# Conditioned linear attention block with layer norms, modulated SiLU and residual output

A Trainium2 kernel in raw Bass, and a series of changes to it. Each change is traced through the code, then its result is given.

The kernel handles two batches of sixteen 128-token tiles, each 512 wide, that the sync queue loads into the eight-slot ring `x_in` and, for the residual, into the three-slot ring `res`. The Scalar engine normalises tiles and takes exponentials. The tensor engine transposes and multiplies, with operands split into high and low float32r parts, and the Vector engine and Pool form the low parts, maxima, statistics and residual sums. For each batch, keys and masked inputs build a state over all tokens. Queries then read that state, the result is normalised, scaled, passed through SiLU, projected and added to the residual, with the output work of batch 0 laid beside the input work of batch 1. Every engine has its own instruction stream, and only named semaphores with cumulative counts order one stream against another.

## The inputs

The reference program's inputs, by name, type and shape:

~~~text
x: float32 [2, 2048, 512]
cond_2048: float32 [2, 1024]
mask_BxSx1_fk1: float32 [2, 2048, 1]
L0_cond_ln_w: float32 [512]
L0_cond_ln_b: float32 [512]
L0_cond_Wq: float32 [512, 512]
L0_cond_bq: float32 [512]
L0_cond_Wk: float32 [512, 512]
L0_cond_bk: float32 [512]
L0_cond_Wv: float32 [512, 512]
L0_cond_bv: float32 [512]
L0_cond_W_emb: float32 [1024, 1024]
L0_cond_b_emb: float32 [1024]
L0_cond_ln2_w: float32 [512]
L0_cond_ln2_b: float32 [512]
L0_cond_W_out: float32 [512, 512]
L0_cond_b_out: float32 [512]
~~~

## The kernel

This version passes the check below. Parts that the changes do not touch are left out, as marked.

~~~python
from contextlib import ExitStack
import concourse.bass as bass
from concourse import mybir
F32 = mybir.dt.float32
F32R = mybir.dt.float32r
U32 = mybir.dt.uint32
I32 = mybir.dt.int32
ALU = mybir.AluOpType
ACT = mybir.ActivationFunctionType
AX_X = mybir.AxisListType.X
P = 128
EPS = 1e-5
MASK_PENALTY = 1e6
RSQRT_SEED = 0x5F3759DF
def cond_linear_attention(nc, x, cond, mask, ln_w, ln_b, wq, bq, wk, bk, wv, bv, w_emb, b_emb,
                          ln2_w, ln2_b, w_out, b_out, out):
    B, S, D = x.shape
    TE = cond.shape[1]
    DH = 64
    NB = D // P
    NT = 4
    T = S // P
    NTE = TE // P
    H = D // DH
    YW = P + 2
    YS = 2 * P
    XR = 8
    YR = 6
    SR = T
    RR = 3
    HI, LO = 3, 2
    assert NB == 4 and H == 8 and B == 2 and NTE == 8 and T == 16
    x_tok = x.rearrange("b (n p) d -> p (b n) d", p=P)
    out_tok = out.rearrange("b (n p) d -> p (b n) d", p=P)
    LNW, LNB, LN2W, LN2B, BEMB = 0, NB, 2 * NB, 3 * NB, 4 * NB
    COND = BEMB + 2 * NB
    MASK = COND + B * NTE
    ROWS = MASK + B * T
    FIRST = LN2W
    XC = [[(0, 2), (2, 6), (6, 10), (10, 14), (14, 16)]] * 2
    YC = [[(0, 4), (4, 8), (8, 12), (12, 14), (14, 16)], [(0, 2), (2, 4), (4, 6), (6, 9), (9, 12), (12, 14), (14, 16)]]
    HT = 12
    YF = 8
    LATE = 2
    def nth_chunk(chunks, b, n):
        return sum(len(chunks[k]) for k in range(b)) + next(i for i, (_, e) in enumerate(chunks[b]) if n < e) + 1
    with ExitStack() as ctx:
        def sb(name, shape, dt=F32):
            return ctx.enter_context(nc.sbuf_tensor(name, shape, dt))
        def sem(name):
            return ctx.enter_context(nc.semaphore(name))
        ps = ctx.enter_context(nc.psum_tensor("ps", [P, 8, 512], F32))
        KB, QB, TB, OB, ZB, YB, YTB = 0, 1, 2, 3, 4, 5, 7
# ... lines 54 to 116 left out
        def u_of(m):
            if m >= T:
                return yt_bank(m)
            return u[:] if m < HT or m % 2 == 0 else y[:, 4, :]
        def th_of(m):
            if m >= T:
                return (th, u)[m % 2][:]
            return th[:] if m < HT or m % 2 == 0 else y[:, 5, :]
        def o_bank(m):
            return ps[:, OB if m < HT or m % 2 else ZB, :]
        def z_bank(m):
            return ps[:, YTB if m == 1 else ZB, :]
        def masked_by_act(n):
            return n >= 3 and n % 2 == 1
        def flat(t):
            return t.rearrange("p f c -> p (f c)")
        wk_raw, wq_raw, wo_raw = y[:, 0:4], kf[:, 4:8], eq[:, 6:10]
        bias_part, bv_all = kf[:, 15, :], kf[:, 14, :]
        wemb = [eq[:, 10 + t, :] for t in range(4)] + [kf[:, 10 + t, :] for t in range(4)] + \
            [y[:, 4, :], y[:, 5, :], res[:, 0, :], res[:, 1, :], res[:, 2, :], flat(eqT[:, 0]), flat(eqT[:, 1]), u[:]]
        emb_rows = [th[:], flat(eqT[:, 0])]
        ln_rows = eq[0:FIRST, 15, 0:P]
        vec_rows = eq[0:ROWS - FIRST, 15, P:2 * P]
        semb = eq[:, 15, 2 * P:4 * P].rearrange("p (t c) -> p t c", t=NTE)
        names = """table_ok ln_in vec_in wk_in0 wk_in1 wq_in wv_in wo_in bk_in bq_in bias_in ident0 ident_ok part_ok ones_ok pick_ok
            vec_ps cols_ok lnbw_ok kb_ps bq_part bq_copy bq_ps bv_part bv_copy bv_ps bk_ok bq_ok row_ok
            wk_hi_ok wk_lo_ok wq_hi_ok wq_lo_ok wv_ok wo_hi_ok wo_lo_ok
            sig_ok semb_step semb_ok emb_ps emb_ok embT_ps embc_ok ab_step att0 wemb_in0 wemb_in1
            pen_ok xstat x_norm xm_ok z_ok zm_act zT_ps zT_hi_ok zT_lo_ok
            k_ps k_sum k_max q_ps q_sum q_max q_shift q_exp kmT_ps kcol_ok kmax_ps
            k_shift k_exp ek_hi_ok ek_lo_ok zm_ok zm_hi_ok zm_lo_ok g_ps g_done gT_a gT_d den_sum den_ok
            att_ps den_ps rz_ok att_step
            eqT_ps eqT_ok eqT1_ps eqT1_ok y_ps y_rec y_ok ystat y_norm y_mom y_step yn_ok yn_late ynT_ps u_ok th_ok h_ok h_hi_ok h_lo_ok
            o_ps o_ok res_b""".split()
        s = {n: sem(n) for n in names}
        x_pair = [sem(f"x_pair{j}") for j in range(XR // 2)]
        res_in = [sem(f"res_in{t}") for t in range(RR)]
        stored = [sem(f"stored{t}") for t in range(RR)]
        def blk(t, n):
            return t[:, n * P:(n + 1) * P]
        def nth_masked(b, n, by_act):
            mine = [k for k in range(T) if masked_by_act(k) == by_act]
            return b * len(mine) + mine.index(n) + 1
        def x_use(b, state, n):
            k = 2 * T * b + T * state + n
            return k % XR, x_pair[k // 2 % (XR // 2)], 16 * (k // XR + 1)
        block = ctx.enter_context(nc.Block())
        @block.sync
        def _(sp):
            def load_x(b, state, n):
                at, landed, _ = x_use(b, state, n)
                sp.dma_start(x_in[:, at:at + 2, :], x_tok[:, T * b + n:T * b + n + 2, :]).then_inc(landed, 16)
            def load_res(m):
                sp.dma_start(res[:, m % RR, :], x_tok[:, m, :]).then_inc(res_in[m % RR], 16)
            def store(m):
                sp.wait_ge(s["o_ok"], m + 1)
                sp.dma_start(out_tok[:, m, :], res[:, m % RR, :]).then_inc(stored[m % RR], 16)
            def refill(m):
                if m >= 0 and m + RR < B * T:
                    sp.wait_ge(stored[m % RR], 16 * (m // RR + 1))
                    load_res(m + RR)
            def spread(v, to, done):
                sp.dma_start(to, v.rearrange("(o d) -> o d", o=1).broadcast_to([P, D])).then_inc(s[done], 16)
            load_x(0, 0, 0)
            for v, at in ((ln2_w, LN2W), (ln2_b, LN2B), (b_emb, BEMB)):
# ... lines 182 to 229 left out
            for t in range(RR):
                sp.wait_ge(stored[t], 16 * ((B * T - t + RR - 1) // RR))
        @block.scalar
        def _(act):
# ... lines 234 to 242 left out
            act.dma_start(wq_raw, wq.rearrange("(c p) n -> p c n", p=P)).then_inc(s["wq_in"], 16)
            def normalise_x(b, n):
                at, _, _ = x_use(b, 0, n)
                act.wait_ge(s["x_norm"], nth_chunk(XC, b, n))
                act.activation(x_in[:, at, :], x_in[:, at, :], ACT.Identity, bias=x_shift[:, n:n + 1],
                               scale=x_r[:, n:n + 1]).then_inc(s["z_ok"], 1)
            def zT_high(b, n):
                m = T * b + n
                act.wait_ge(s["zT_ps"], m + 1)
                if m >= 2:
                    act.wait_ge(s["q_ps"], m - 1)
                copy(flat(zT_hi[:, n % 2]), z_bank(m), "zT_hi_ok")
            def exp_q(b, n):
                act.wait_ge(s["q_shift"], T * b + n + 1)
                if b:
                    act.wait_ge(s["eqT_ps"], n + 1)
                elif 6 <= n < 6 + NB:
                    act.wait_ge(s["wo_lo_ok"], n - 5)
                act.activation(eq[:, n, :], qs[:], ACT.Exp).then_inc(s["q_exp"], 1)
            def exp_k(b, n):
                act.wait_ge(s["k_shift"], T * b + n + 1)
                act.activation(kf[:, n, :], kf[:, n, :], ACT.Exp).then_inc(s["k_exp"], 1)
            def place_free(b, n):
                if n >= HI:
                    act.wait_ge(s["g_ps"], T * b + n - HI + 1)
                elif b and n == HI - 1:
                    act.wait_ge(s["o_ps"], HT)
# ... lines 270 to 273 left out
            def zm_high(b, n):
# ... lines 275 to 281 left out
                else:
                    act.wait_ge(s["zm_ok"], nth_masked(b, n, False))
                place_free(b, n)
                copy(zm_hi[:, n % HI, :], x_in[:, at, :], "zm_hi_ok")
            def state_steps(b, last=lambda n: None):
                for n in range(T):
                    if n + 2 < T:
                        exp_k(b, n + 2)
                        zm_high(b, n + 2)
                        ek_high(b, n + 2)
                    last(n)
                for j in (0, 2):
                    act.wait_ge(s["g_done"], (NB - 1) * b + j + 1)
                    copy(gT[:, j, :], ps[:, j, :], "gT_a")
# ... lines 296 to 303 left out
            def turned_q_in_place(n):
                act.wait_ge(s["eqT1_ps"], n + 1)
                copy(eq[:, n, :], ps[:, TB if n < T - 1 else KB, :], "eqT1_ok")
            def normalise_y(m):
                act.wait_ge(s["y_norm"], nth_chunk(YC, m // T, m % T))
                act.activation(y_of(m), y_of(m), ACT.Identity, bias=y_shift[:, m % SR:m % SR + 1],
                               scale=y_r[:, m % SR:m % SR + 1]).then_inc(s["yn_ok"], 1)
# ... lines 311 to 323 left out
            def h_high(m):
                act.wait_ge(s["h_ok"], m + 1)
                if m in (HT, HT + 1):
                    act.wait_ge(s["q_ps"], 2 * T + m - HT - 1)
                elif m in (HT + 2, HT + 3):
                    act.wait_ge(s["k_ps"], 2 * T)
                elif m >= 2:
                    act.wait_ge(s["o_ps"], m - 1 if m < HT else m - 3)
                copy(h_hi(m), th_of(m), "h_hi_ok")
# ... lines 333 to 393 left out
            for t in range(T):
                if t + 1 < T:
                    zT_high(1, t + 1)
                if t + 1 < T:
                    turned_q(t + 1)
                if t >= NT:
                    normalise_y(t - NT)
                if t >= 5:
                    h_high(t - 5)
                if t:
                    exp_q(1, t - 1)
                if t < NT:
                    normalise_x(1, t + 2)
                if t >= 2:
                    turned_q_in_place(t - 2)
                if t == T - 1:
                    normalise_y(HT)
                if NT <= t < T - 2:
                    normalise_x(1, t + 2)
                if t >= NT:
                    scale_shift(t - NT)
            h_high(HT - 1)
            zm_high(1, 0)
            normalise_y(HT + 1)
            exp_k(1, 0)
            ek_high(1, 0)
            scale_shift(HT)
# ... lines 421 to 426 left out
            def last_outputs(n):
                if n == 2:
                    h_high(HT + 1)
                if n == 7:
                    normalise_y(HT + 2)
                    normalise_y(HT + 3)
                if n == 9:
                    scale_shift(HT + 2)
                if n == 11:
                    h_high(HT + 2)
# ... lines 437 to 455 left out
        def _(pool):
            pool.memset(ident[:], 0.0).then_inc(s["ident0"], 1)
            pool.wait_ge(s["ident0"], 1)
            pool.affine_select(out=ident[:], in_=ident[:], compare_op=ALU.not_equal, fill=1.0, base=0,
                               pattern=[[-1, P]], channel_multiplier=1).then_inc(s["ident_ok"], 1)
            def q_shift(b, n):
                pool.wait_ge(s["q_max"], T * b + n + 1)
                q_heads = qs[:].rearrange("p (h d) -> p h d", h=H)
                pool.tensor_tensor(q_heads, q_heads, qmax[:].unsqueeze(2).broadcast_to([P, H, DH]),
                                   ALU.subtract).then_inc(s["q_shift"], 1)
            def h_low(m):
                pool.wait_ge(s["h_hi_ok"], m + 1)
                if 2 <= m < HT:
                    pool.wait_ge(s["o_ps"], m - 1)
                elif m >= T:
                    pool.wait_ge(s["o_ps"], m - 3)
                pool.tensor_tensor(h_lo(m), th_of(m), h_hi(m).bitcast(F32), ALU.subtract).then_inc(s["h_lo_ok"], 1)
            def add_bias(m):
                pool.wait_ge(res_in[m % RR], 16 * (m // RR + 1))
                pool.tensor_tensor(res[:, m % RR, :], res[:, m % RR, :], bo_all[:], ALU.add).then_inc(s["res_b"], 1)
            steps_done = [0]
            def y_root(m):
# ... lines 478 to 482 left out
                def step(ins):
                    steps_done[0] += 1
                    ins.then_inc(s["y_step"], 1)
                    pool.wait_ge(s["y_step"], steps_done[0])
                pool.wait_ge(s["y_mom"], c - len(YC[0]) + 1)
                root, r = st["y"][:, of].bitcast(F32), y_r[:, tiles]
                for k in range(3):
                    step(pool.tensor_tensor(st["b"][:, of], st["v"][:, of], root, ALU.mult))
                    step(pool.tensor_tensor(st["a"][:, of], st["b"][:, of], root, ALU.mult))
                    step(pool.tensor_scalar(st["b"][:, of], st["a"][:, of], -0.5, 1.5, ALU.mult, ALU.add))
                    step(pool.tensor_tensor(r, st["b"][:, of], root, ALU.mult))
                    root = r
                step(pool.tensor_tensor(st["a"][:, of], st["mv"][:, of, 0], r, ALU.mult))
                pool.tensor_scalar(y_shift[:, tiles], st["a"][:, of], -1.0, None, ALU.mult).then_inc(s["y_norm"], 1)
            for n in range(T):
                if 2 <= n < 2 + NB:
                    f = n - 2
                    pool.wait_ge(s["wo_hi_ok"], f + 1)
                    pool.tensor_tensor(wo_lo[:, f, :], wo_raw[:, f, :], wo_hi[:, f, :].bitcast(F32),
                                       ALU.subtract).then_inc(s["wo_lo_ok"], 1)
            pool.wait_ge(s["bias_in"], 32)
            for t in range(T):
                if t >= 5:
                    h_low(t - 5)
                    add_bias(t - 5)
# ... lines 508 to 526 left out
        def _(dve):
            def carry():
                dve.memset(go[:], 0.0)
            steps_of = {"xstat": 0, "ystat": 0}
# ... lines 531 to 575 left out
            def x_masked(b, c):
                first, end = XC[b][c]
                of = slice(first, end)
                m = cols[:, MASK + T * b + first:MASK + T * b + end]
                dve.wait_ge(s["x_norm"], nth_chunk(XC, b, first))
                dve.tensor_tensor(xm_r[:, of], x_r[:, of], m, ALU.mult).then_inc(s["xm_ok"], 1)
                dve.scalar_tensor_tensor(out=xm_shift[:, of], in0=x_shift[:, of], scalar=1.0, in1=m,
                                         op0=ALU.add, op1=ALU.mult).then_inc(s["xm_ok"], 1)
            def x_part(b, n):
                c, t = n // NT + 2, n % NT
                first, end = XC[b][min(c, len(XC[b]) - 1)]
                if c < len(XC[b]):
                    if t < (end - first) // 2:
                        x_tile_stats(b, first + 2 * t)
                        x_tile_stats(b, first + 2 * t + 1)
                    elif t == 3 and b:
                        x_masked(b, c)
            def x_part_end(b, n):
                if n // NT + 2 < len(XC[b]):
                    x_finish(b, n // NT + 2, ((), (0,), (1, 2), (3,))[n % NT])
            def zT_low(b, n):
                dve.wait_ge(s["zT_hi_ok"], T * b + n + 1)
                dve.tensor_tensor(flat(zT_lo[:, n % 2]), z_bank(T * b + n), flat(zT_hi[:, n % 2]).bitcast(F32),
                                  ALU.subtract).then_inc(s["zT_lo_ok"], 1)
            def k_tile(b, n):
                m = T * b + n
                dve.wait_ge(s["k_ps"], m + 1)
                dve.scalar_tensor_tensor(out=kf[:, n, :], in0=ps[:, OB if m == 1 else KB, :], scalar=pen[:, m:m + 1],
                                         in1=bk_all[:], op0=ALU.add, op1=ALU.add).then_inc(s["k_sum"], 1)
                if n:
                    dve.wait_ge(s["k_sum"], m + 1)
                    if n > 1:
                        dve.wait_ge(s["k_max"], (T - 1) * b + n - 1)
                    dve.tensor_tensor(km[:], kf[:, 0, :] if n == 1 else km[:], kf[:, n, :],
                                      ALU.max).then_inc(s["k_max"], 1)
            def q_add(b, n):
                m = T * b + n
                dve.wait_ge(s["q_ps"], m + 1)
                if m:
                    dve.wait_ge(s["q_exp"], m)
                dve.tensor_tensor(qs[:], ps[:, TB if m == 1 else QB, :], bq_all[:], ALU.add).then_inc(s["q_sum"], 1)
            def q_top(b, n):
                m = T * b + n
                dve.wait_ge(s["q_sum"], m + 1)
                q_heads = qs[:].rearrange("p (h d) -> p h d", h=H)
                dve.tensor_reduce(qmax[:], q_heads, AX_X, ALU.max).then_inc(s["q_max"], 1)
                if b == 0:
                    dve.wait_ge(s["q_max"], m + 1)
                    dve.tensor_tensor(q_heads, q_heads, qmax[:].unsqueeze(2).broadcast_to([P, H, DH]),
                                      ALU.subtract).then_inc(s["q_shift"], 1)
            def keys_top(b):
                dve.wait_ge(s["kmT_ps"], b + 1)
                dve.tensor_reduce(kcol[:], ps[:, YB, :].rearrange("p (j c) -> p j c", j=NB), AX_X,
                                  ALU.max).then_inc(s["kcol_ok"], 1)
            def masked_z(b, n):
                at, landed, value = x_use(b, 1, n)
                dve.wait_ge(landed, value)
                dve.wait_ge(s["xm_ok"], 2 * nth_chunk(XC, b, n))
                dve.tensor_scalar(x_in[:, at, :], x_in[:, at, :], xm_r[:, n:n + 1], xm_shift[:, n:n + 1],
                                  ALU.mult, ALU.add).then_inc(s["zm_ok"], 1)
            def place_free(b, n):
                if n >= LO:
                    dve.wait_ge(s["g_ps"], T * b + n - LO + 1)
                elif b and n == LO - 1:
                    dve.wait_ge(s["o_ps"], HT)
            def zm_low(b, n):
                at, _, _ = x_use(b, 1, n)
                dve.wait_ge(s["zm_hi_ok"], T * b + n + 1)
                place_free(b, n)
                dve.tensor_tensor(zm_lo[:, n % LO, :], x_in[:, at, :], zm_hi[:, n % HI, :].bitcast(F32),
                                  ALU.subtract).then_inc(s["zm_lo_ok"], 1)
            def k_less_max(b, n):
                dve.wait_ge(s["kmax_ps"], b + 1)
                dve.tensor_tensor(kf[:, n, :], kf[:, n, :], ps[:, YB + 1, :], ALU.subtract).then_inc(s["k_shift"], 1)
            def ek_low(b, n):
                dve.wait_ge(s["ek_hi_ok"], T * b + n + 1)
                place_free(b, n)
                dve.tensor_tensor(ek_lo[:, n % LO, :], kf[:, n, :], ek_hi[:, n % HI, :].bitcast(F32),
                                  ALU.subtract).then_inc(s["ek_lo_ok"], 1)
            def state_steps(b, beside=lambda n: None):
                for n in range(T):
                    if 2 <= n + 1 < T:
                        zm_low(b, n + 1)
                        ek_low(b, n + 1)
                    if n + 3 < T:
                        k_less_max(b, n + 3)
                        if not masked_by_act(n + 3):
                            masked_z(b, n + 3)
                    beside(n)
                for j in (1, 3):
                    if j == 1:
                        dve.wait_ge(s["g_done"], (NB - 1) * b + 2)
                    else:
                        dve.wait_ge(s["g_ps"], T * b + T)
                    dve.tensor_copy(gT[:, j, :], ps[:, j, :]).then_inc(s["gT_d"], 1)
# ... lines 671 to 685 left out
            def att_blocks(b):
# ... lines 687 to 690 left out
                for h in range(2):
                    r = slice(DH * h, DH * h + DH)
                    dve.tensor_tensor(att[r, :, DH * h:DH * h + DH],
                                      ps[r, YB + 1, :].rearrange("p (q h d) -> p q h d", q=NB, h=2)[:, :, h, :],
                                      rz[r, :].unsqueeze(2).broadcast_to([DH, NB, DH]), ALU.mult).then_inc(s["att_step"], 1)
            def y_tile(m):
                tile = ps[:, y_bank(m):y_bank(m) + 2, :].rearrange("p k (q c) -> p (k q) c", c=YS)
                rec_m = rec[:, m % 2, :].rearrange("p (q h) -> p q h", h=2)
                dve.wait_ge(s["y_ps"], m + 1)
                if m >= 2:
                    dve.wait_ge(s["y_ok"], m - 1)
                dve.reciprocal(rec_m, tile[:, :, P:YW]).then_inc(s["y_rec"], 1)
                dve.wait_ge(s["y_rec"], m + 1)
                if YR <= m < T:
                    dve.wait_ge(s["ynT_ps"], m - YR + 1)
                dve.tensor_tensor(y_of(m).rearrange("p (q h d) -> p q h d", q=NB, h=2),
                                  tile[:, :, 0:P].rearrange("p q (h d) -> p q h d", h=2),
                                  rec_m.unsqueeze(3).broadcast_to([P, NB, 2, DH]), ALU.mult).then_inc(s["y_ok"], 1)
            def y_raw(m):
                c = nth_chunk(YC, m // T, m % T) - 1
                first, _ = (YC[0] + YC[1])[c]
                dve.wait_ge(s["y_ok"], m + 1)
                tile_stats(y_of(m), yst[c % 2], m % T - first, "ystat")
            def y_finish(m, parts=range(4)):
                c = nth_chunk(YC, m // T, m % T) - 1
                first, end = (YC[0] + YC[1])[c]
                if m % T == end - 1:
                    of = slice(first, end)
                    if m >= T and first == YF - 2 and 3 in parts:
                        dve.wait_ge(s["y_norm"], c)
                    for k in parts:
                        finish_part(k, (yst if m < T else yst_ps)[c % 2], end - first, y_r[:, of], y_shift[:, of], "ystat", "y_norm")
            def y_moments(m):
                c = nth_chunk(YC, 1, m % T) - 1
                first, end = (YC[0] + YC[1])[c]
                if m % T == end - 1:
                    st = yst[c % 2]
                    dve.wait_ge(s["ystat"], steps_of["ystat"])
                    if c >= len(YC[0]) + 2:
                        dve.wait_ge(s["y_norm"], c - 1)
                    carry()
                    for t in range(end - first):
                        steps_of["ystat"] += 1
                        dve.bn_aggr(st["mv"][:, t, :], st["raw"][:, t, :]).then_inc(s["ystat"], 1)
                    dve.wait_ge(s["ystat"], steps_of["ystat"])
                    of = slice(0, end - first)
                    steps_of["ystat"] += 1
                    dve.tensor_scalar(st["v"][:, of], st["mv"][:, of, 1], EPS, None, ALU.add).then_inc(s["ystat"], 1)
                    dve.wait_ge(s["ystat"], steps_of["ystat"])
                    steps_of["ystat"] += 1
                    dve.tensor_scalar(st["bits"][:, of], st["v"][:, of].bitcast(U32), 1, None,
                                      ALU.logical_shift_right).then_inc(s["ystat"], 1)
                    dve.wait_ge(s["ystat"], steps_of["ystat"])
                    dve.tensor_scalar(st["y"][:, of], st["bits"][:, of], -1.0, float(RSQRT_SEED), ALU.mult,
                                      ALU.add).then_inc(s["y_mom"], 1)
            def normalise_late(m):
                dve.wait_ge(s["y_norm"], nth_chunk(YC, m // T, m % T))
                dve.tensor_scalar(y_of(m), y_of(m), y_r[:, m % SR:m % SR + 1], y_shift[:, m % SR:m % SR + 1],
                                  ALU.mult, ALU.add).then_inc(s["yn_late"], 1)
            def silu(m):
                dve.wait_ge(s["th_ok"], m + 1)
                dve.scalar_tensor_tensor(out=th_of(m), in0=th_of(m), scalar=1.0, in1=u_of(m),
                                         op0=ALU.add, op1=ALU.mult).then_inc(s["h_ok"], 1)
            def out_tile(m):
                dve.wait_ge(s["o_ps"], m + 1)
                dve.wait_ge(s["res_b"], m + 1)
                dve.tensor_tensor(res[:, m % RR, :], o_bank(m), res[:, m % RR, :], ALU.add).then_inc(s["o_ok"], 1)
            dve.memset(part[:], 1.0 / 32).then_inc(s["part_ok"], 1)
            dve.memset(att[:], 0.0).then_inc(s["att0"], 1)
            dve.memset(semb, 0.0).then_inc(s["semb_step"], 1)
            dve.wait_ge(s["att0"], 1)
            dve.memset(att[0:DH, :, P:P + 1], 1.0).then_inc(s["att0"], 1)
            dve.memset(att[DH:P, :, P + 1:P + 2], 1.0).then_inc(s["att0"], 1)
            dve.memset(ones[:], 1.0).then_inc(s["ones_ok"], 1)
            dve.wait_ge(s["ident_ok"], 1)
# ... lines 766 to 773 left out
            def weight_low(lo, raw, hi, step, f):
                dve.wait_ge(s[step + "_hi_ok"], f + 1)
                dve.scalar_tensor_tensor(out=lo[:, f, :], in0=raw[:, f, :], scalar=cols[:, LNW + f:LNW + f + 1],
                                         in1=hi[:, f, :].bitcast(F32), op0=ALU.mult,
                                         op1=ALU.subtract).then_inc(s[step + "_lo_ok"], 1)
            weight_low(wk_lo, wk_raw, wk_hi, "wk", 0)
            weight_low(wk_lo, wk_raw, wk_hi, "wk", 1)
# ... lines 781 to 789 left out
            x_finish(0, 1)
            dve.wait_ge(s["cols_ok"], 2)
            dve.tensor_scalar(pen[:], cols[:, MASK:ROWS], 1.0, MASK_PENALTY, ALU.subtract, ALU.mult).then_inc(s["pen_ok"], 1)
            dve.wait_ge(s["bk_in"], 16)
            dve.wait_ge(s["kb_ps"], 1)
            dve.tensor_tensor(bk_all[:], bk_all[:], ps[:, YB, :], ALU.add).then_inc(s["bk_ok"], 1)
            dve.wait_ge(s["bk_ok"], 1)
            dve.wait_ge(s["pen_ok"], 1)
            k_tile(0, 0)
            k_tile(0, 1)
            dve.wait_ge(s["bq_in"], 16)
            dve.wait_ge(s["bq_ps"], 1)
            dve.tensor_tensor(bq_all[:], bq_all[:], ps[:, YB + 1, :], ALU.add).then_inc(s["bq_ok"], 1)
            dve.wait_ge(s["bq_ok"], 1)
            zT_low(0, 2)
            q_add(0, 0)
            q_top(0, 0)
            dve.tensor_tensor(lnb_w[:], cols[:, LNB:LNB + NB], cols[:, LNW:LNW + NB], ALU.subtract).then_inc(s["lnbw_ok"], 1)
            x_part(0, 0)
            q_add(0, 1)
            zT_low(0, 3)
            q_top(0, 1)
            k_tile(0, 2)
            q_add(0, 2)
            q_top(0, 2)
            x_part(0, 1)
            x_part_end(0, 1)
            x_part_end(0, 2)
            for n in range(3, T):
# ... lines 819 to 824 left out
                if n == T - 2:
                    dve.wait_ge(s["wv_ok"], NB)
                k_tile(0, n)
                if n < T - 2:
# ... lines 829 to 844 left out
                if 10 <= n < 10 + NB:
                    f = n - 10
                    dve.scalar_tensor_tensor(out=wv_mod[:, f, :], in0=wv_mod[:, f, :],
                                             scalar=cols[:, LNW + f:LNW + f + 1], in1=bv_all,
                                             op0=ALU.mult, op1=ALU.add).then_inc(s["wv_ok"], 1)
            masked_z(0, 0)
            masked_z(0, 1)
# ... lines 852 to 893 left out
                if t % NT == 3:
                    x_part(1, t)
                if t == 1:
                    condition_scale()
            keys_top(1)
            y_raw(T - 1)
            silu(HT - 1)
            masked_z(1, 0)
            k_less_max(1, 0)
            out_tile(HT - 2)
            k_less_max(1, 1)
            zm_low(1, 0)
            q_add(1, T - 1)
            ek_low(1, 0)
            q_top(1, T - 1)
            masked_z(1, 1)
            k_less_max(1, 2)
            masked_z(1, 2)
            silu(HT)
            out_tile(HT - 1)
            zm_low(1, 1)
            ek_low(1, 1)
            def last_outputs(n):
                if n == 1:
                    silu(HT + 1)
                if 3 <= n < 7:
                    y_finish(T - 1, (n - 3,))
                if n == 10:
                    silu(HT + 2)
            state_steps(1, last_outputs)
            att_blocks(1)
            y_tile(T)
            y_tile(T + 1)
            y_raw(T)
            y_raw(T + 1)
            y_moments(T + 1)
# ... lines 930 to 932 left out
            out_tile(HT)
            y_tile(T + 3)
            y_raw(T + 3)
            y_moments(T + 3)
            out_tile(HT + 1)
            out_tile(HT + 2)
            y_tile(T + 4)
            silu(T)
            y_tile(T + 5)
            y_raw(T + 4)
            silu(T + 1)
            y_raw(T + 5)
            y_moments(T + 5)
            y_tile(T + 6)
            y_tile(T + 7)
            out_tile(HT + 3)
            y_raw(T + 6)
            y_raw(T + 7)
            for m in range(T, 2 * T):
                if m > T:
                    out_tile(m - 1)
                if m + 2 < 2 * T:
                    silu(m + 2)
                for k, parts in ((m + 6, (2, 3)), (m + 7, (0, 1))):
                    if T + 6 < k < 2 * T:
                        y_finish(k, parts)
                if m + 8 < 2 * T:
                    y_tile(m + 8)
                    y_raw(m + 8)
                if 2 * T - LATE <= m + 5 < 2 * T:
                    normalise_late(m + 5)
            out_tile(2 * T - 1)
        @block.tensor
        def _(pe):
            def split_product(o, a, bb, start, stop):
                pe.matmul(o, a[0], bb[0], start=start, stop=False)
                pe.matmul(o, a[0], bb[1], start=False, stop=False)
                return pe.matmul(o, a[1], bb[0], start=False, stop=stop)
            def turn(o, i):
                return pe.transpose(o, i, ident[0:i.shape[0], 0:i.shape[0]])
            def turn_z(b, n):
                m = T * b + n
                at, _, _ = x_use(b, 0, n)
                pe.wait_ge(s["z_ok"], m + 1)
                if m > 1:
                    pe.wait_ge(s["zT_lo_ok"], m)
                for f in range(NB):
                    last = turn(blk(z_bank(m), f), blk(x_in[:, at, :], f))
                last.then_inc(s["zT_ps"], 1)
            def product_k(b, n):
                m = T * b + n
                if m == 0:
                    pe.wait_ge(s["zT_hi_ok"], 1)
                    for f in range(NB):
                        pe.wait_ge(s["wk_lo_ok"], f + 1)
                        for w in (wk_hi, wk_lo):
                            pe.matmul(ps[:, KB, :], zT_hi[:, 0, f, :], w[:, f, :], start=(f == 0 and w is wk_hi), stop=False)
                    pe.wait_ge(s["zT_lo_ok"], 1)
                    for f in range(NB):
                        last = pe.matmul(ps[:, KB, :], zT_lo[:, 0, f, :], wk_hi[:, f, :], start=False, stop=(f == NB - 1))
                pe.wait_ge(s["zT_lo_ok"], m + 1)
                if m >= 2:
                    pe.wait_ge(s["k_sum"], m if m > 2 else 1)
                if b and n == 0:
                    pe.wait_ge(s["gT_a"], 1)
                for f in range(NB if m else 0):
                    last = split_product(ps[:, OB if m == 1 else KB, :], (zT_hi[:, n % 2, f, :], zT_lo[:, n % 2, f, :]),
                                         (wk_hi[:, f, :], wk_lo[:, f, :]), f == 0, f == NB - 1)
                last.then_inc(s["k_ps"], 1)
            def product_q(b, n):
                m = T * b + n
                if m >= 2:
                    pe.wait_ge(s["q_sum"], m if m > 2 else 1)
                if b and n == 0:
                    pe.wait_ge(s["gT_d"], 1)
                for f in range(NB):
                    if m == 0:
                        pe.wait_ge(s["wq_lo_ok"], f + 1)
                    last = split_product(ps[:, TB if m == 1 else QB, :], (zT_hi[:, n % 2, f, :], zT_lo[:, n % 2, f, :]),
                                         (wq_hi[:, f, :], wq_lo[:, f, :]), f == 0, f == NB - 1)
                last.then_inc(s["q_ps"], 1)
            def key_bias(f):
                last = pe.matmul(ps[:, YB, :], cols[:, LNB + f:LNB + f + 1].broadcast_to([P, P]), wk_raw[:, f, :],
                                 start=(f == 0), stop=(f == NB - 1))
                if f == NB - 1:
                    last.then_inc(s["kb_ps"], 1)
# ... lines 1019 to 1032 left out
            def condition_columns():
                pe.wait_ge(s["emb_ok"], 2)
                for k in range(2 * NB):
                    last = pe.matmul(ps[:, YTB, B * k:B * k + B], blk(emb_rows[k // NB], k % NB), pick[:], start=True, stop=True)
                last.then_inc(s["embT_ps"], 1)
            def turn_kmax(b):
                pe.wait_ge(s["k_max"], (T - 1) * (b + 1))
                if b:
                    pe.wait_ge(s["y_ok"], T)
                for j in range(NB):
                    last = turn(blk(ps[:, YB, :], j), blk(km, j))
                last.then_inc(s["kmT_ps"], 1)
            def spread_kmax(b):
                pe.wait_ge(s["kcol_ok"], b + 1)
                for j in range(NB):
                    last = turn(blk(ps[:, YB + 1, :], j), kcol[:, j:j + 1].broadcast_to([P, P]))
                last.then_inc(s["kmax_ps"], 1)
            def sum_exponentials():
                for r in range(0, T, 4):
                    for k in range(4):
                        last = pe.matmul(ps[32 * k:32 * k + 32, YB, :], ones[:], kf[:, r + k, :], start=(r == 0), stop=(r == T - 4))
                last.then_inc(s["den_sum"], 1)
# ... lines 1055 to 1090 left out
            def products_att(b):
                pe.wait_ge(s["gT_a"], 2 * b + 2)
                pe.wait_ge(s["gT_d"], 2 * b + 2)
                pe.wait_ge(s["wv_ok"], NB)
                for q in range(NB):
                    for f in range(NB):
# ... lines 1097 to 1104 left out
            def product_y(m):
                pe.wait_ge(s["eqT_ok" if m < T else "eqT1_ok"], m % T + 1)
                if m % T == 0:
                    pe.wait_ge(s["att_step"], 2 * (m // T) + 2)
                if m and m <= T:
                    pe.wait_ge(s["y_ok"], m)
                elif T + 1 < m < T + YF:
                    pe.wait_ge(s["y_ok"], m - 1)
                elif m >= T + YF:
                    pe.wait_ge(s["y_ok"], m)
                elif m:
                    pe.wait_ge(s["eqT1_ok"], T)
                for q in range(NB):
                    bank, at = y_bank(m) + q // 2, (q % 2) * YS
                    last = pe.matmul(ps[:, bank, at:at + YW], eqT[:, m % 2, q, :] if m < T else blk(eq[:, m - T, :], q),
                                     att[:, q, :], start=True, stop=True)
                last.then_inc(s["y_ps"], 1)
            def turn_y(m):
                if m < 2 * T - LATE:
                    pe.wait_ge(s["yn_ok"], m + 1)
                else:
                    pe.wait_ge(s["yn_late"], m - 2 * T + LATE + 1)
                if m == 0:
                    pe.wait_ge(s["embc_ok"], B)
                elif m < T:
                    pe.wait_ge(s["u_ok"], NB * m)
                elif m == T:
                    pe.wait_ge(s["eqT1_ok"], T)
                elif m == T + 1:
                    pe.wait_ge(s["u_ok"], NB * T)
                elif m > T + 1:
                    pe.wait_ge(s["h_ok"], m - 1)
                for f in range(NB):
                    last = turn(blk(yt_bank(m), f), blk(y_of(m), f))
                last.then_inc(s["ynT_ps"], 1)
            def product_out(m):
                pe.wait_ge(s["h_lo_ok"], m + 1)
                if m:
                    pe.wait_ge(s["o_ok"], m if m <= HT else m - 1)
                if m == HT + 1:
                    pe.wait_ge(s["gT_d"], 4)
                if m == 0:
                    pe.wait_ge(s["wo_lo_ok"], NB)
                for f in range(NB):
                    last = split_product(o_bank(m), (blk(h_hi(m), f), blk(h_lo(m), f)),
                                         (wo_hi[:, f, :], wo_lo[:, f, :]), f == 0, f == NB - 1)
                last.then_inc(s["o_ps"], 1)
            pe.wait_ge(s["ident_ok"], 1)
            pe.wait_ge(s["ln_in"], 2 * 16)
            turn(ps[:, YB, 0:FIRST], ln_rows).then_inc(s["vec_ps"], 1)
            pe.wait_ge(s["cols_ok"], 1)
            pe.wait_ge(s["wk_in0"], 16)
            key_bias(0)
            turn_z(0, 0)
            turn_z(0, 1)
            key_bias(1)
            product_k(0, 0)
            product_k(0, 1)
            pe.wait_ge(s["vec_in"], 5 * 16)
            turn(ps[:, YB + 1, 0:ROWS - FIRST], vec_rows).then_inc(s["vec_ps"], 1)
            pe.wait_ge(s["wk_in1"], 16)
            key_bias(2)
            key_bias(3)
            pe.wait_ge(s["wq_in"], 16)
            bias_parts(cols[:, LNB:LNB + NB], wq_raw, "bq_part")
# ... lines 1170 to 1191 left out
            pe.wait_ge(s["emb_ok"], 1)
            condition(1)
            turn_kmax(0)
            product_q(0, T - 2)
            spread_kmax(0)
            product_q(0, T - 1)
            pe.wait_ge(s["ones_ok"], 1)
            for n in range(T):
                product_g(0, n)
            sum_exponentials()
            pe.wait_ge(s["pick_ok"], 1)
            condition_columns()
            products_att(0)
            turn_q(0)
            turn_z(1, 0)
            for t in range(T):
                if t + 1 < T:
                    turn_z(1, t + 1)
                product_k(1, t)
                if t + 1 < T:
                    turn_q(t + 1)
                if t < T - 1:
                    product_q(1, t)
                if t >= 2:
                    turn_q_in_place(t - 2)
                if t == 0:
                    pe.wait_ge(s["att0"], 3)
                product_y(t)
                if t >= 4:
                    turn_y(t - 4)
                if t >= 5:
                    product_out(t - 5)
            turn_kmax(1)
            turn_y(HT)
            spread_kmax(1)
            product_q(1, T - 1)
            product_out(HT - 1)
            turn_y(HT + 1)
            for n in range(T):
                product_g(1, n)
                if n in (9, 12):
                    turn_y(HT + n // 3 - 1)
            sum_exponentials()
            products_att(1)
            turn_q_in_place(T - 2)
            turn_q_in_place(T - 1)
            product_y(T)
            product_y(T + 1)
            product_out(HT)
            product_y(T + 2)
            product_y(T + 3)
            product_out(HT + 1)
            product_out(HT + 2)
            turn_y(T)
            turn_y(T + 1)
            product_y(T + 4)
            product_y(T + 5)
            product_out(HT + 3)
            product_y(T + 6)
            product_y(T + 7)
            turn_y(T + 2)
            for m in range(T, 2 * T):
                product_out(m)
                if m + 3 < 2 * T:
                    turn_y(m + 3)
                if m + YF < 2 * T:
                    product_y(m + YF)
_INS = ["x", "cond_2048", "mask_BxSx1_fk1"] + ["L0_cond_" + n for n in (
    "ln_w", "ln_b", "Wq", "bq", "Wk", "bk", "Wv", "bv", "W_emb", "b_emb", "ln2_w", "ln2_b", "W_out", "b_out")]
def kernel(**inputs):
# ... lines 1262 to 1267 left out
    for name in _INS:
        a = _np.ascontiguousarray(inputs[name])
        arrays[f"in_{name}_dram"] = a
        args.append(nc.dram_tensor(f"in_{name}_dram", a.shape, _mybir.dt.from_np(a.dtype), kind="ExternalInput").ap())
    shape = _np.shape(inputs["x"])
    args.append(nc.dram_tensor("out_dram", shape, _mybir.dt.float32, kind="ExternalOutput").ap())
# ... lines 1274 to 1277 left out
~~~

## The check

Each version is built for the chip and then run in the instruction-level simulator with its race detector on. The run must end, and the outputs must be finite and agree with the reference within bounds. A version can fail by a data race (a PSUM bank conflict among them), a semaphore race, a deadlock, NaN or inf, wrong values, a read of memory that it has not written, or a refusal by the build. The simulator fills memory that was never written with NaN and refuses most reads of bytes that still belong to an earlier tile.

## Change 1, to the kernel above

~~~diff
--- before.py
+++ after.py
@@ -256,8 +256,6 @@
                 act.wait_ge(s["q_shift"], T * b + n + 1)
                 if b:
                     act.wait_ge(s["eqT_ps"], n + 1)
-                elif 6 <= n < 6 + NB:
-                    act.wait_ge(s["wo_lo_ok"], n - 5)
                 act.activation(eq[:, n, :], qs[:], ACT.Exp).then_inc(s["q_exp"], 1)
             def exp_k(b, n):
                 act.wait_ge(s["k_shift"], T * b + n + 1)
@@ -621,6 +619,7 @@
                 dve.tensor_reduce(qmax[:], q_heads, AX_X, ALU.max).then_inc(s["q_max"], 1)
                 if b == 0:
                     dve.wait_ge(s["q_max"], m + 1)
+                    carry()
                     dve.tensor_tensor(q_heads, q_heads, qmax[:].unsqueeze(2).broadcast_to([P, H, DH]),
                                       ALU.subtract).then_inc(s["q_shift"], 1)
             def keys_top(b):
~~~

The change removes exp_q's batch-0 wait on wo_lo_ok for tiles 6 to 9 and adds a carry() call before the qs subtraction in q_top. Two things are to be checked: whether every Pool read of wo_raw in eq[:, 6:10] is ordered before exp_q overwrites that tile, and whether the subtraction still starts only after qmax is written.

`wo_raw` is `eq[:, 6:10]`, so Pool's subtraction into `wo_lo[:, f, :]` reads `eq` tile 6 + f; it waits on `wo_hi_ok` and raises `wo_lo_ok`. On the Scalar engine `exp_q(0, 6 + f)` writes that same tile. The removed line asked `wo_lo_ok` for n - 5 = f + 1, exactly Pool's increment for that read. What remains is `act.wait_ge(s["q_shift"], T * b + n + 1)`. In batch 0 `q_shift` comes from the Vector subtraction in `q_top`, which follows `q_max`, `q_sum` and PE's `q_ps`. The other printed wait on `wo_lo_ok`, in `product_out(0)`, belongs to batch 1's loop. Scalar can therefore overwrite tile 6 while Pool still reads f = 0.

At the subtraction the order is the wait on `q_max`, the memset, then the subtraction, so `qmax` is written first. The memset of `go` carries no `then_inc`, but the passing kernel's `y_moments` already calls `carry()` in the same form. The failure is the unordered write of `eq`: a data race at the first reused tile.

Verdict: it fails with a data race.

Result: the version failed with a data race.

~~~text
RaceCondition: Single-core race (core 0)
WRITE(eq) without proper synchronization with prior op READ(eq) which is Pool instruction #8, but this WRITE is only synchronized with Pool instructions through #7.
Prior Instruction I-1371 :  PL TensorTensor wait:S[wo_hi_ok]>=1 out=[dt.float32r@wo_lo_set:[[2048, 128], [1, 512]]] in=[dt.float32@eq_set+3072:[[8192, 128], [1, 512]], dt.float32@wo_hi_set:[[2048, 128], [1, 512]]] op=AluOpType.subtract  update:S[wo_lo_ok]++1
Current Instruction I-358 : ACT Activation wait:S[q_shift]>=7 out=[dt.float32@eq_set+3072:[[8192, 128], [1, 512]]] in=[dt.float32@qs_set:[[512, 128], [1, 512]], 0, 1, 0] func=ActivationFunctionType.Exp  update:S[q_exp]++1
~~~

## Change 2, to the kernel above

~~~diff
--- before.py
+++ after.py
@@ -906,18 +906,17 @@
             q_add(1, T - 1)
             ek_low(1, 0)
             q_top(1, T - 1)
-            masked_z(1, 1)
+            out_tile(HT - 1)
+            zm_low(1, 1)
+            ek_low(1, 1)
             k_less_max(1, 2)
             masked_z(1, 2)
             silu(HT)
-            out_tile(HT - 1)
-            zm_low(1, 1)
-            ek_low(1, 1)
             def last_outputs(n):
-                if n == 1:
+                if 1 <= n < 5:
+                    y_finish(T - 1, (n - 1,))
+                if n == 5:
                     silu(HT + 1)
-                if 3 <= n < 7:
-                    y_finish(T - 1, (n - 3,))
                 if n == 10:
                     silu(HT + 2)
             state_steps(1, last_outputs)
@@ -945,13 +944,14 @@
             y_moments(T + 5)
             y_tile(T + 6)
             y_tile(T + 7)
+            silu(T + 2)
             out_tile(HT + 3)
             y_raw(T + 6)
             y_raw(T + 7)
             for m in range(T, 2 * T):
                 if m > T:
                     out_tile(m - 1)
-                if m + 2 < 2 * T:
+                if T < m < 2 * T - 2:
                     silu(m + 2)
                 for k, parts in ((m + 6, (2, 3)), (m + 7, (0, 1))):
                     if T + 6 < k < 2 * T:
~~~

The change reorders Vector-engine calls around batch 1's state steps, takes out masked_z(1, 1), moves silu(HT + 1) to step 5 and y_finish(T - 1) to steps 1-4, and hoists silu(T + 2). Two things are to be checked: whether x_in tile 1 is masked and zm_ok reaches every awaited count, and whether h_high(HT + 1) gets its h_ok without blocking the zm_hi_ok that earlier Vector steps need.

`masked_by_act(n)` holds for odd n from 3, so Vector masks nine tiles per batch: 0, 1, 2 and the even ones to 14. Batch 0 leaves `zm_ok` at 9 and `masked_z(1, 0)` makes it 10. Scalar's `zm_high(1, 1)` waits for `nth_masked(1, 1, False)` = 9 + 1 + 1 = 11. With `masked_z(1, 1)` gone, the next increment is that of `masked_z(1, 2)`, now placed below `zm_low(1, 1)`. That call waits for `zm_hi_ok` at T + 2 = 18, and `zm_high(1, 0)` left it at 17. Vector waits for Scalar's copy of tile 1; Scalar waits for a mask queued behind Vector's wait. Both queues are strict FIFO, so neither moves.

`h_high(HT + 1)` is a second fault. Scalar issues it in `last_outputs(2)`, ahead of `zm_high(1, 5)`, and it wants `h_ok` at 14. Vector raises that in step 5, behind step 4's `zm_low(1, 5)`. It lies inside `state_steps`, after `zm_low(1, 1)`, so the kernel deadlocks on `zm_ok` first.

Verdict: it deadlocks.

Result: the version deadlocked.

~~~text
DeadlockException: Deadlock detected!
simulate(): machine quiescent with 11 timeline(s) still parked — deadlock:
  Core 0: ACT waits for DVE, DVE waits for ACT.
  Core 0: ACT is stuck at I-953 (Activation, kernel.py:235): zm_ok (Sem171) is 10 and must be >= 11. DVE I-3034 (TensorScalarPtr, kernel.py:634) would add 1, but comes 6 instructions after I-3025, where DVE is stuck; 6 more instructions would add to it.
  Core 0: DVE is stuck at I-3025 (EventSemaphore, just before kernel.py:645): zm_hi_ok (Sem172) is 17 and must be >= 18. ACT I-953 (Activation, kernel.py:235) would add 1, but ACT is stuck at it; 14 more instructions would add to it.
[cut]
~~~

## Change 3, to the kernel above

This one passes the check and is taken as given; a later change starts from it.

~~~diff
--- before.py
+++ after.py
@@ -38,7 +38,7 @@
     ROWS = MASK + B * T
     FIRST = LN2W
     XC = [[(0, 2), (2, 6), (6, 10), (10, 14), (14, 16)]] * 2
-    YC = [[(0, 4), (4, 8), (8, 12), (12, 14), (14, 16)], [(0, 2), (2, 4), (4, 6), (6, 9), (9, 12), (12, 14), (14, 16)]]
+    YC = [[(0, 4), (4, 8), (8, 12), (12, 14), (14, 16)], [(0, 2), (2, 4), (4, 6), (6, 9), (9, 12), (12, 16)]]
     HT = 12
     YF = 8
     LATE = 2
@@ -256,8 +256,6 @@
                 act.wait_ge(s["q_shift"], T * b + n + 1)
                 if b:
                     act.wait_ge(s["eqT_ps"], n + 1)
-                elif 6 <= n < 6 + NB:
-                    act.wait_ge(s["wo_lo_ok"], n - 5)
                 act.activation(eq[:, n, :], qs[:], ACT.Exp).then_inc(s["q_exp"], 1)
             def exp_k(b, n):
                 act.wait_ge(s["k_shift"], T * b + n + 1)
@@ -402,13 +400,11 @@
                     h_high(t - 5)
                 if t:
                     exp_q(1, t - 1)
-                if t < NT:
-                    normalise_x(1, t + 2)
                 if t >= 2:
                     turned_q_in_place(t - 2)
                 if t == T - 1:
                     normalise_y(HT)
-                if NT <= t < T - 2:
+                if t + 2 < T:
                     normalise_x(1, t + 2)
                 if t >= NT:
                     scale_shift(t - NT)
@@ -495,6 +491,7 @@
                 step(pool.tensor_tensor(st["a"][:, of], st["mv"][:, of, 0], r, ALU.mult))
                 pool.tensor_scalar(y_shift[:, tiles], st["a"][:, of], -1.0, None, ALU.mult).then_inc(s["y_norm"], 1)
             for n in range(T):
+                q_shift(0, n)
                 if 2 <= n < 2 + NB:
                     f = n - 2
                     pool.wait_ge(s["wo_hi_ok"], f + 1)
@@ -617,12 +614,8 @@
             def q_top(b, n):
                 m = T * b + n
                 dve.wait_ge(s["q_sum"], m + 1)
-                q_heads = qs[:].rearrange("p (h d) -> p h d", h=H)
-                dve.tensor_reduce(qmax[:], q_heads, AX_X, ALU.max).then_inc(s["q_max"], 1)
-                if b == 0:
-                    dve.wait_ge(s["q_max"], m + 1)
-                    dve.tensor_tensor(q_heads, q_heads, qmax[:].unsqueeze(2).broadcast_to([P, H, DH]),
-                                      ALU.subtract).then_inc(s["q_shift"], 1)
+                dve.tensor_reduce(qmax[:], qs[:].rearrange("p (h d) -> p h d", h=H), AX_X,
+                                  ALU.max).then_inc(s["q_max"], 1)
             def keys_top(b):
                 dve.wait_ge(s["kmT_ps"], b + 1)
                 dve.tensor_reduce(kcol[:], ps[:, YB, :].rearrange("p (j c) -> p j c", j=NB), AX_X,
@@ -796,14 +789,14 @@
             dve.wait_ge(s["bk_ok"], 1)
             dve.wait_ge(s["pen_ok"], 1)
             k_tile(0, 0)
-            k_tile(0, 1)
+            zT_low(0, 2)
             dve.wait_ge(s["bq_in"], 16)
             dve.wait_ge(s["bq_ps"], 1)
             dve.tensor_tensor(bq_all[:], bq_all[:], ps[:, YB + 1, :], ALU.add).then_inc(s["bq_ok"], 1)
             dve.wait_ge(s["bq_ok"], 1)
-            zT_low(0, 2)
             q_add(0, 0)
             q_top(0, 0)
+            k_tile(0, 1)
             dve.tensor_tensor(lnb_w[:], cols[:, LNB:LNB + NB], cols[:, LNW:LNW + NB], ALU.subtract).then_inc(s["lnbw_ok"], 1)
             x_part(0, 0)
             q_add(0, 1)
@@ -939,19 +932,20 @@
             y_tile(T + 4)
             silu(T)
             y_tile(T + 5)
+            silu(T + 1)
             y_raw(T + 4)
-            silu(T + 1)
             y_raw(T + 5)
             y_moments(T + 5)
             y_tile(T + 6)
             y_tile(T + 7)
+            silu(T + 2)
             out_tile(HT + 3)
             y_raw(T + 6)
             y_raw(T + 7)
             for m in range(T, 2 * T):
                 if m > T:
                     out_tile(m - 1)
-                if m + 2 < 2 * T:
+                if T < m < 2 * T - 2:
                     silu(m + 2)
                 for k, parts in ((m + 6, (2, 3)), (m + 7, (0, 1))):
                     if T + 6 < k < 2 * T:
@@ -1005,6 +999,8 @@
                     pe.wait_ge(s["q_sum"], m if m > 2 else 1)
                 if b and n == 0:
                     pe.wait_ge(s["gT_d"], 1)
+                if m == 0:
+                    pe.wait_ge(s["x_norm"], 2)
                 for f in range(NB):
                     if m == 0:
                         pe.wait_ge(s["wq_lo_ok"], f + 1)
@@ -1155,9 +1151,9 @@
             pe.wait_ge(s["cols_ok"], 1)
             pe.wait_ge(s["wk_in0"], 16)
             key_bias(0)
+            key_bias(1)
             turn_z(0, 0)
             turn_z(0, 1)
-            key_bias(1)
             product_k(0, 0)
             product_k(0, 1)
             pe.wait_ge(s["vec_in"], 5 * 16)
@@ -1219,12 +1215,13 @@
                 product_y(t)
                 if t >= 4:
                     turn_y(t - 4)
+                if t == T - 1:
+                    turn_kmax(1)
                 if t >= 5:
                     product_out(t - 5)
-            turn_kmax(1)
-            turn_y(HT)
             spread_kmax(1)
             product_q(1, T - 1)
+            turn_y(HT)
             product_out(HT - 1)
             turn_y(HT + 1)
             for n in range(T):
@@ -1246,10 +1243,10 @@
             turn_y(T + 1)
             product_y(T + 4)
             product_y(T + 5)
+            turn_y(T + 2)
             product_out(HT + 3)
             product_y(T + 6)
             product_y(T + 7)
-            turn_y(T + 2)
             for m in range(T, 2 * T):
                 product_out(m)
                 if m + 3 < 2 * T:
~~~

## Change 4, on top of change 3

~~~diff
--- before.py
+++ after.py
@@ -937,15 +937,12 @@
             y_raw(T + 5)
             y_moments(T + 5)
             y_tile(T + 6)
+            y_raw(T + 6)
             y_tile(T + 7)
-            silu(T + 2)
-            out_tile(HT + 3)
-            y_raw(T + 6)
             y_raw(T + 7)
             for m in range(T, 2 * T):
-                if m > T:
-                    out_tile(m - 1)
-                if T < m < 2 * T - 2:
+                out_tile(m - 1)
+                if m + 2 < 2 * T:
                     silu(m + 2)
                 for k, parts in ((m + 6, (2, 3)), (m + 7, (0, 1))):
                     if T + 6 < k < 2 * T:
@@ -975,21 +972,14 @@
                 last.then_inc(s["zT_ps"], 1)
             def product_k(b, n):
                 m = T * b + n
-                if m == 0:
-                    pe.wait_ge(s["zT_hi_ok"], 1)
-                    for f in range(NB):
-                        pe.wait_ge(s["wk_lo_ok"], f + 1)
-                        for w in (wk_hi, wk_lo):
-                            pe.matmul(ps[:, KB, :], zT_hi[:, 0, f, :], w[:, f, :], start=(f == 0 and w is wk_hi), stop=False)
-                    pe.wait_ge(s["zT_lo_ok"], 1)
-                    for f in range(NB):
-                        last = pe.matmul(ps[:, KB, :], zT_lo[:, 0, f, :], wk_hi[:, f, :], start=False, stop=(f == NB - 1))
                 pe.wait_ge(s["zT_lo_ok"], m + 1)
                 if m >= 2:
                     pe.wait_ge(s["k_sum"], m if m > 2 else 1)
                 if b and n == 0:
                     pe.wait_ge(s["gT_a"], 1)
-                for f in range(NB if m else 0):
+                for f in range(NB):
+                    if m == 0:
+                        pe.wait_ge(s["wk_lo_ok"], f + 1)
                     last = split_product(ps[:, OB if m == 1 else KB, :], (zT_hi[:, n % 2, f, :], zT_lo[:, n % 2, f, :]),
                                          (wk_hi[:, f, :], wk_lo[:, f, :]), f == 0, f == NB - 1)
                 last.then_inc(s["k_ps"], 1)
@@ -999,8 +989,6 @@
                     pe.wait_ge(s["q_sum"], m if m > 2 else 1)
                 if b and n == 0:
                     pe.wait_ge(s["gT_d"], 1)
-                if m == 0:
-                    pe.wait_ge(s["x_norm"], 2)
                 for f in range(NB):
                     if m == 0:
                         pe.wait_ge(s["wq_lo_ok"], f + 1)
@@ -1151,9 +1139,9 @@
             pe.wait_ge(s["cols_ok"], 1)
             pe.wait_ge(s["wk_in0"], 16)
             key_bias(0)
-            key_bias(1)
             turn_z(0, 0)
             turn_z(0, 1)
+            key_bias(1)
             product_k(0, 0)
             product_k(0, 1)
             pe.wait_ge(s["vec_in"], 5 * 16)
~~~

The change folds the first product_k into the common split_product loop, drops product_q's x_norm wait, restores key_bias(1)'s later place, and moves silu(T + 2) and out_tile(HT + 3) into the final Vector loop. Two things are to be checked: whether zT_lo_ok and wk_lo_ok reach their counts without k_ps, and whether y_tile(T + 7) can complete before out_tile(HT + 3) raises o_ok.

The old `m == 0` block waited for `zT_hi_ok` at 1, `wk_lo_ok` at 1 to 4 and `zT_lo_ok` at 1, and only its last matmul raised `k_ps`. The common loop asks `zT_lo_ok` for 1, then `wk_lo_ok` for 1 to 4; `zT_low` itself waits on `zT_hi_ok`. PE signals nothing between these waits in either form, so the increments demanded before `k_ps` are the same. `zT_high(0, 0)` needs `turn_z(0, 0)` alone, its `q_ps` wait starting at m = 2. `product_q(0, 0)` reads operands covered by `zT_lo_ok` and `wq_lo_ok`. `key_bias(1)` accumulates in bank `YB`; the transposes before it write `ZB` and `YTB`.

`y_tile(T + 7)` asks `y_ps` for 24, and `product_y(T + 7)` asks `y_ok` for 22, raised by `y_tile(T + 5)`. Ahead on PE, `product_out(HT + 3)` asks `o_ok` for 14, from `out_tile(HT + 1)`. PE first asks for 16 in `product_out(T + 1)`, after `product_y(T + 7)`. Matmuls complete in program order, per the Trainium skill's TensorE page, so `out_tile(HT + 3)` finds `o_ps` at 16. `silu(T + 2)` now stands behind that call and two `y_raw` calls, which wait for Vector's own `y_ok`; PE first asks for its `h_ok` count, 19, in `turn_y(T + 4)`, after `product_out(T + 1)`.

Verdict: it passes the check.

Result: the version passed the check.

## Change 5, on top of change 4

~~~diff
--- before.py
+++ after.py
@@ -893,24 +893,24 @@
             silu(HT - 1)
             masked_z(1, 0)
             k_less_max(1, 0)
+            masked_z(1, 1)
+            k_less_max(1, 1)
             out_tile(HT - 2)
-            k_less_max(1, 1)
             zm_low(1, 0)
             q_add(1, T - 1)
             ek_low(1, 0)
             q_top(1, T - 1)
-            masked_z(1, 1)
+            out_tile(HT - 1)
+            zm_low(1, 1)
+            ek_low(1, 1)
             k_less_max(1, 2)
             masked_z(1, 2)
             silu(HT)
-            out_tile(HT - 1)
-            zm_low(1, 1)
-            ek_low(1, 1)
             def last_outputs(n):
-                if n == 1:
+                if 1 <= n < 5:
+                    y_finish(T - 1, (n - 1,))
+                if n == 5:
                     silu(HT + 1)
-                if 3 <= n < 7:
-                    y_finish(T - 1, (n - 3,))
                 if n == 10:
                     silu(HT + 2)
             state_steps(1, last_outputs)
@@ -932,8 +932,8 @@
             y_tile(T + 4)
             silu(T)
             y_tile(T + 5)
+            y_raw(T + 4)
             silu(T + 1)
-            y_raw(T + 4)
             y_raw(T + 5)
             y_moments(T + 5)
             y_tile(T + 6)
~~~

The change reorders Vector-engine calls before batch 1's state steps, moves y_finish(T - 1) to steps 1-4 and silu(HT + 1) to step 5, and swaps silu(T + 1) with y_raw(T + 4). Two things are to be checked: whether zm_low(1, 1) and ek_low(1, 1) get their inputs without silu(HT), and whether h_high(HT + 1) gets its h_ok without blocking the zm_hi_ok that earlier Vector steps need.

`zm_low(1, 1)` waits for `zm_hi_ok` at 18. `zm_high(1, 1)` asks `zm_ok` for 11, which `masked_z(1, 1)` raises further up the Vector queue. For `ek_low(1, 1)`, `exp_k(1, 1)` asks `k_shift` for 18, raised by `k_less_max(1, 1)`, also above. `silu(HT)` raises only `h_ok`, so neither call draws a count from it.

In Scalar's `state_steps`, step n issues `exp_k`, `zm_high` and `ek_high` for tile n + 2, then `last(n)`. After step 2's `zm_high(1, 4)`, `zm_hi_ok` is 16 + 5 = 21. `last_outputs(2)` is `h_high(HT + 1)`, which waits for `h_ok` at 14; `zm_high(1, 5)` comes in step 3, behind it. Vector's step n issues `zm_low(1, n + 1)` before `beside(n)`. `silu(HT)` left `h_ok` at 13, and `silu(HT + 1)` now sits in `beside(5)`. Step 4 comes first, and its `zm_low(1, 5)` needs `zm_hi_ok` at 22. Scalar waits for `silu(HT + 1)`, which stands behind a Vector wait on `zm_high(1, 5)`, which stands behind Scalar's wait: a deadlock.

Verdict: it deadlocks.

Result: the version deadlocked.

~~~text
DeadlockException: Deadlock detected!
simulate(): machine quiescent with 7 timeline(s) still parked — deadlock:
  Core 0: DVE waits for ACT, ACT waits for DVE.
  Core 0: DVE is stuck at I-3091 (EventSemaphore, just before kernel.py:638): zm_hi_ok (Sem172) is 21 and must be >= 22. ACT I-1006 (Activation, kernel.py:235) would add 1, but comes 6 instructions after I-997, where ACT is stuck; 10 more instructions would add to it.
  Core 0: ACT is stuck at I-997 (EventSemaphore, just before kernel.py:235): h_ok (Sem200) is 13 and must be >= 14. DVE I-3118 (TensorScalarPtr, kernel.py:745) would add 1, but comes 16 instructions after I-3091, where DVE is stuck; 18 more instructions would add to it.
[cut]
~~~
